# A change to a kernel

A Trainium2 kernel in raw Bass. Each change is traced through the code before it is run; then its result is given, and at the end why.

## The inputs

From the reference program:

~~~python
kernel_name = 'mk_prb_d1_jaxref_r8_8d8976'
~~~

The reference program's inputs, by name, type and shape:

~~~text
L0_attn_x: float32 [16, 256, 128]
L0_attn_Wq: float32 [1024, 128]
L0_attn_Wk: float32 [1024, 128]
L0_attn_Wv: float32 [1024, 128]
L0_attn_Wa: float32 [1024, 128]
L0_attn_ba: float32 [1024]
L0_attn_Wb: float32 [16, 128]
L0_attn_bb: float32 [16]
L0_attn_Wg: float32 [16, 128]
L0_attn_bg: float32 [16]
L0_attn_WaR: float32 [1024, 128]
L0_attn_baR: float32 [1024]
L0_attn_Wo: float32 [128, 1024]
L0_attn_ln_w: float32 [128]
L0_attn_ln_b: float32 [128]
L0_ffn_w1_w: float32 [512, 128]
L0_ffn_w1_s: float32 [512]
L0_ffn_w2_w: float32 [512, 128]
L0_ffn_w2_s: float32 [512]
L0_ffn_h1_w: float32 [512, 512]
L0_ffn_h1_s: float32 [512]
L0_ffn_h2_w: float32 [512, 512]
L0_ffn_h2_s: float32 [512]
L0_ffn_w3_w: float32 [128, 512]
L0_ffn_w3_s: float32 [128]
~~~

## The kernel

This version passes the check below. Parts that the changes do not touch are left out, as marked.

~~~python
import math
from contextlib import ExitStack
import numpy as np
import concourse.bass as bass
from concourse import mybir
F32 = mybir.dt.float32
I32 = mybir.dt.int32
ALU = mybir.AluOpType
ACT = mybir.ActivationFunctionType
AX = mybir.AxisListType
P = 128
B, T, DM = 16, 256, 128
# ... lines 13 to 16 left out
QD = H // 4
NQ = B * QD
LAST = NQ - 1
C = 64
NCH = T // C
SUB = 32
MID = SUB // 2 - 1
BASE = 16
NM = 2 * NCH * 2
RING = 4
EPS = 1e-5
NORM_MIN2 = 1e-24
NORM_SHIFT = 20
# ... lines 30 to 36 stand in the diff
M_ID, M_BD, M_TRI, M_Z0, M_Z1 = 0, 128, 256, 448, 480
NCONST = 512
SEMAPHORES = {
    "ld_const": "constants loaded", "ld_x": "x loaded", "ld_ffn": "FFN weights and scales loaded",
    "ld_small": "norm's affine, beta's, gamma's and the decays' biases, beta's and gamma's weights loaded",
    "dve_link": "VectorE's last step of the norms", "x_ready": "centred rows", "xc_sq": "their squares",
    "stat_ready": "variances", "rstd_sq": "deviations", "xn_ready": "first norm", "norm_done": "second norm",
    "xnT_ps": "four norm tiles turned in PSUM", "xnT_sb": "they are in SBUF",
    "bg_ps": "512 tokens of beta's and gamma's products", "bg_ready": "beta and gamma of 512 tokens in SBUF",
    "bg_out": "their table in DRAM", "nba": "negated decay biases",
    "up_ps": "up and gate products of 128 hidden units", "silu_sb": "silu of the gate", "h1_sb": "hidden layer 1",
    "g1_ps": "products of layer 2", "g1_sb": "their gelu", "g2_ps": "products of layer 3", "g2_sb": "their gelu",
# ... lines 49 to 55 stand in the diff
    "cl_s": "S's held in range", "cl_r": "R's held in range", "ls_sb": "log decays of S", "lr_sb": "log decays of R",
    "n2_cl": "squared norms held above the floor", "rn_ln": "their logarithms", "rn_sb": "one over the norms",
    "kn": "normed k", "cum": "running sums of log decays within a chunk (2)", "dm": "sums from the anchors",
    "dfar": "first halves' sums from the second anchor, and second anchor to chunk's end", "vt_sb": "v in SBUF",
    "e_rel": "decays from the anchor", "e_k": "decays to the anchor", "e_full": "decays from the chunk's begin, and of the chunk",
    "kb": "k times beta and gamma", "kdiag": "K^ of the own half", "kfar": "K^ of the first half for the second",
    "kk": "k's operands", "kq": "all operands of the products", "kf": "k against the state", "ea1": "one over S's gate", "kfull": "operands against the state",
    "kend": "k decayed to the chunk's end", "kT_ps": "turned in PSUM (2)", "kT_sb": "turned in SBUF (2)",
# ... lines 64 to 70 stand in the diff
    "ss_ps": "S's update (3)", "ss_sb": "S after the chunk (3)", "sp_ps": "predictions (4)", "sr_sub": "v less prediction (4)", "r_sb": "clipped (4)",
    "rw_ps": "what R foretells (3)", "rw_sb": "right-hand side (3)", "ry_ps": "solved (4)", "ry_sb": "in SBUF (4)",
    "rs_ps": "R's update (3)", "rs_sb": "R after the chunk (3)", "o_ps": "outputs in PSUM", "o_sb": "in SBUF",
    "out_ps": "output projection in PSUM", "acc_in": "the batch's rows of acc in SBUF", "acc_add": "projection added", "stored": "output in DRAM",
}
def constant_tiles():
    r = np.arange(P)[:, None]
    c = np.arange(P)[None, :]
    out = np.zeros((P, NCONST), np.float32)
# ... lines 80 to 82 left out
    for kind, strict in enumerate((1, 0, 1)):
        out[:, M_TRI + kind * C:M_TRI + (kind + 1) * C] = s + strict <= t
    for i in range(2):
        out[:, M_Z0 + i * BASE:M_Z0 + (i + 1) * BASE] = (r // SUB % 2 == i) & (r % SUB < BASE)
    out[:, M_Z1:M_Z1 + SUB] = r % C < SUB
    return out
def delta_rule_layer(nc, x, win, woT, wbg_in, bbg_in, nb_in, lnw, lnb,
                     w1T, w2T, h1T, h2T, w3T, s1, s2, sh1, sh2, s3, consts, out):
    ctx = ExitStack()
    with ctx:
        def sb(name, cols, dt=F32, rows=P):
# ... lines 94 to 104 left out
        def v3(ap, a):
            return ap.rearrange("p (a c) -> p a c", a=a)
# ... lines 107 to 130 left out
        with ExitStack() as pb:
            def sbb(name, cols, rows=P):
                return pb.enter_context(nc.sbuf_tensor(name, [rows, cols], F32))
# ... lines 134 to 138 left out
            rst = sbb("rst", 2 * T)
            q = sbb("q", 2 * T)
            ksq = sbb("ksq", 2 * T)
            n2 = sbb("n2", 2 * T)
            kn = sbb("kn", 2 * T)
            ea = sbb("ea", 4 * T)
            ea1 = sbb("ea1", 2 * (T - C))
            dk = sbb("dk", 4 * T + 2 * T + NM)
            cum = sbb("cum", 4 * T)
            erel = sbb("erel", 4 * T)
            ek = sbb("ek", 4 * T + 2 * T + NM)
            efull = sbb("efull", 4 * (T - C))
            beta = sbb("beta", 4 * T)
            kb = sbb("kb", 4 * T)
            Kt = sbb("Kt", NM * 96)
            kend = sbb("kend", 4 * (T - C))
            kq = sbb("kq", 5 * 2 * T)
            KQF = ring("KQF", RING, 5 * 2 * (T - C))
            dec = ring("dec", RING, NM)
            vt = ring("vt", RING, 2 * T)
            kendT = ring("kendT", RING, 4 * (T - C))
# ... lines 160 to 169 stand in the diff
            P1 = sbb("P1", NM * SUB)
            Sst = ring("Sst", 2, P)
            Rst = ring("Rst", 2, P)
            wS = ring("wS", 2, P)
            yS = ring("yS", 2, P)
            wR = ring("wR", 2, P)
            yR = ring("yR", 2, P)
            rS = ring("rS", 2, P)
# ... lines 178 to 185 stand in the diff
        hd = [slice(h * DH, (h + 1) * DH) for h in range(2)]
        def kqf(n, kind, p, c):
            o = (kind * 2 + p) * (T - C) + (c - 1) * C
            return KQF[n % RING][:, o:o + C]
        def prod(n, y, c, p, kind):
            o = ((c * 2 + p) * (3 - y) + kind) * C
            return (AS, AR)[y][n % 3][:, o:o + C]
        def zf(n, y, c, p):
            m = y * 2 * NCH + c * 2 + p
            return Zf[n % 2][:, m * C:(m + 1) * C]
        def pc(t, p):
            return t[:, p * DH:(p + 1) * DH]
        def on(n):
            return 0 <= n <= LAST
        def need(eng, name, value):
            if value > 0:
                eng.wait_ge(s[name], value)
        @block.sync
        def _(sp):
# ... lines 205 to 213 left out
            sp.dma_start(v3(hw1[:, :], 4), h1T.rearrange("(k p) n -> p k n", p=P)).then_inc(s["ld_ffn"], 16)
            sp.dma_start(v3(hw2[:, :], 4), h2T.rearrange("(k p) n -> p k n", p=P)).then_inc(s["ld_ffn"], 16)
            sp.dma_start(v3(w3[:, :], 4), w3T.rearrange("(k p) n -> p k n", p=P)).then_inc(s["ld_ffn"], 16)
            for i, w in enumerate((s1, s2, sh1, sh2)):
                sp.dma_start(sc[:, 4 * i:4 * i + 4], w).then_inc(s["ld_ffn"], 16)
            sp.dma_start(s3b[:, :], s3.partition_broadcast(P)).then_inc(s["ld_ffn"], 16)
            sp.wait_ge(s["bg_ready"], 8)
            sp.dma_start(beta_dram, btab[0:2 * H, :]).then_inc(s["bg_out"], 16)
            sp.wait_ge(s["ffn_added"], GROUPS + 1)
# ... lines 223 to 229 stand in the diff
            def load_beta(n):
                need(sp, "kb", n)
                for h in range(2):
                    src = beta_dram.rearrange("(g h r) t -> g h r t", g=QD, h=2)[n % QD, h][:, (n // QD) * T:(n // QD + 1) * T]
                    sp.dma_start(v3(beta[hd[h], :], 4), src.partition_broadcast(DH)).then_inc(s["beta_in"], 16)
            def load_wo(n):
                need(sp, "out_ps", n - 1)
# ... lines 237 to 268 stand in the diff
                for j in range(2):
                    blk = slice(j * BASE, (j + 1) * BASE)
                    sp.dma_start(v3(lane_n[j * half_lanes:(j + 1) * half_lanes, :], BASE),
                                 n_dram[n % 2].rearrange("e m s t -> (e m) s t")[:, blk, blk]).then_inc(s["n_in"], 16)
# ... lines 273 to 275 left out
                sp.dma_start(rows[b % 2][:, :], acc_dram[:, b * T:(b + 1) * T]).then_inc(s["acc_in"], 16)
            def store_acc(b):
# ... lines 278 to 298 stand in the diff
        @block.tensor
        def _(pe):
            pe.wait_ge(s["ld_const"], 16)
            for norm, (src, sem, val) in enumerate(((xc, s["xn_ready"], 1), (sq, s["norm_done"], 1))):
                pe.wait_ge(sem, val)
                for gr in range(8):
                    if norm:
                        pe.wait_ge(s["xnT_sb"], gr + 1)
                    for j in range(4):
                        n = 4 * gr + j
                        ins = pe.transpose(bank[gr][:, j * P:(j + 1) * P], src[:, n * P:(n + 1) * P], ident)
# ... lines 310 to 362 left out
            def project_a(n):
                need(pe, "q_sb", n + 1)
                for p in range(2):
                    ins = pe.matmul(PA1[:, p * T:(p + 1) * T], wcol(2, p), xh(n), start=True, stop=True)
                ins.then_inc(s["a_ps"], 1)
            def norms(n):
                need(pe, "k_sq", n + 1)
                need(pe, "er_sb", n + 1)
                pe.matmul(PA1[:, :], cst[:, M_BD:M_BD + P], ksq[:, :], start=True, stop=True).then_inc(s["n2_ps"], 1)
            def project_r(n):
                need(pe, "ea_sb", n + 1)
                for p in range(2):
                    ins = pe.matmul(PA1[:, p * T:(p + 1) * T], wcol(3, p), xh(n), start=True, stop=True)
                ins.then_inc(s["r_ps"], 1)
            def project_v(n):
                need(pe, "n2_cl", n + 1)
                for c in range(NCH):
                    for h in range(2):
                        ins = pe.matmul(PA1[hd[h], c * P:(c + 1) * P], xh(n)[:, c * C:(c + 1) * C], wt[:, 4 * 256 + h * P:4 * 256 + (h + 1) * P],
                                        start=True, stop=True)
                ins.then_inc(s["v_ps"], 1)
            def turn_kend(n):
                need(pe, "kend", n + 1)
                need(pe, "kn", min(n + 2, NQ))
                need(pe, "vt_sb", min(n + 2, NQ))
                for y in range(2):
                    for m in range(6):
                        for h in range(2):
                            ins = pe.matmul((PA0, PA1)[y][hd[h], m * DH:(m + 1) * DH], kend[hd[h], (y * 6 + m) * C:(y * 6 + m + 1) * C],
                                            ident[hd[h], hd[h]], start=True, stop=True)
                    ins.then_inc(s["kT_ps"], 1)
            def products(n, g):
                y, chunks = (0, (g,)) if g < NCH else (1, (2 * (g - NCH), 2 * (g - NCH) + 1))
                kinds, kq_first = (3, 0) if y == 0 else (2, 3)
                dst = (PR0, PR1)[g % 2]
                need(pe, "kq", n + 1)
                need(pe, "kdiag", n + 1)
                need(pe, "kfar", n + 1)
                need(pe, "pr_sb", OPS * n + g - 1)
                for ci, c in enumerate(chunks):
                    for p in range(2):
                        m = (y * 2 + p) * NCH + c
                        o = (ci * 2 + p) * kinds * C
                        for i in range(2):
                            for h in range(2):
                                rhs = v3(kq[hd[h], :], 5)[:, kq_first:kq_first + kinds, p * T + c * C + i * SUB:p * T + c * C + (i + 1) * SUB]
                                ins = pe.matmul(v3(dst[hd[h], o:o + kinds * C], kinds)[:, :, i * SUB:(i + 1) * SUB],
# ... lines 410 to 416 stand in the diff
                for y in range(2):
                    for c in range(NCH):
                        for p in range(2):
                            m = y * 2 * NCH + c * 2 + p
# ... lines 421 to 430 stand in the diff
                        o = m * C + e % 2 * SUB + BASE
                        ins = pe.matmul(IV[e * SUB:e * SUB + BASE, 256 + m * BASE:256 + (m + 1) * BASE], P0[r, m * BASE:(m + 1) * BASE],
                                        Zf[n % 2][r, o:o + BASE], start=True, stop=True)
                ins.then_inc(s["zd0"], 1)
            def level1_nx(n):
                need(pe, "xc", n + 1)
                for y in range(2):
                    for c in range(NCH):
                        for p in range(2):
                            m = y * 2 * NCH + c * 2 + p
                            for h in range(2):
                                r, t = slice(h * C, h * C + SUB), slice(h * C + SUB, (h + 1) * C)
                                ins = pe.matmul(IV[t, m * SUB:(m + 1) * SUB], prod(n, y, c, p, 0)[r, SUB:C], Xc[r, m * SUB:(m + 1) * SUB],
                                                start=True, stop=True)
                ins.then_inc(s["nx1"], 1)
            def level1_zd(n):
                need(pe, "p1_sb", n + 1)
                for m in range(NM):
                    for h in range(2):
                        r, t = slice(h * C, h * C + SUB), slice(h * C + SUB, (h + 1) * C)
                        ins = pe.matmul(IV[r, m * SUB:(m + 1) * SUB], P1[t, m * SUB:(m + 1) * SUB], Zf[n % 2][t, m * C + SUB:(m + 1) * C],
# ... lines 452 to 495 left out
            def s_p(n, c):
# ... lines 497 to 507 left out
            def r_w(n, c):
                need(pe, "rs_sb", 3 * n + c)
                need(pe, "ry_sb", 4 * n + c)
                for p in range(2):
                    for h in range(2):
                        ins = pe.matmul(pc(RB, p)[hd[h], :], kqf(n, KF_R, p, c)[hd[h], :], pc(Rst[c % 2], p)[hd[h], :], start=True, stop=True)
                ins.then_inc(s["rw_ps"], 1)
            def r_y(n, c):
# ... lines 516 to 525 left out
                ins.then_inc(s["ry_ps"], 1)
# ... lines 527 to 534 left out
            def r_o(n, c):
# ... lines 536 to 546 left out
            def project_out(n):
                need(pe, "o_sb", n + 1)
                need(pe, "wo_loaded", (n + 1) * 16)
# ... lines 550 to 556 left out
            def body(k):
                a, b, l, d, e = on(k + 3), on(k + 2), on(k + 1), on(k), on(k - 1)
# ... lines 559 to 642 stand in the diff
        def _(dve):
            chain = [0]
# ... lines 645 to 657 left out
            for i, (src, cen, dst) in enumerate(((xa, xc, xc), (xc, sq, sq))):
                link(dve.tensor_reduce(mean, n3(src), axis=AX.X, op=ALU.add))
                link(dve.tensor_scalar(mean, mean, 1.0 / DM, None, ALU.mult))
                dve.tensor_tensor(n3(cen), n3(src), bc(mean), ALU.subtract).then_inc(s["x_ready"], 1)
# ... lines 662 to 665 left out
                dve.tensor_scalar(var, var, 1.0 / DM, None, ALU.mult).then_inc(s["stat_ready"], 1)
                dve.wait_ge(s["rstd_sq"], i + 1)
                link(dve.reciprocal(rstd, std))
                dve.tensor_tensor(n3(dst), n3(cen), bc(rstd), ALU.mult).then_inc(s["xn_ready"] if i == 0 else s["norm_done"], 1)
# ... lines 670 to 672 left out
            dve.tensor_scalar(nba[:, :], nba[:, :], -1.0, None, ALU.mult).then_inc(s["nba"], 1)
# ... lines 674 to 676 left out
            with dve.Fori(0, GROUPS) as gi:
                for o in range(4):
                    dve.wait_ge(s["silu_sb"], gi * 4 + o + 1)
                    dve.scalar_tensor_tensor(out=hA[:, o * FFN_TOK:(o + 1) * FFN_TOK], in0=bank[2 * (o % 2) + 1][:, :], scalar=sc[:, 4 + o:5 + o],
                                             in1=silu[:, o * FFN_TOK:(o + 1) * FFN_TOK], op0=ALU.mult, op1=ALU.mult).then_inc(s["h1_sb"], 1)
                dve.wait_ge(s["down_ps"], gi + 1)
                dve.tensor_tensor(v3(dn[:, :], 4), v3(bank[4][:, :], 4), s3b[:, :].unsqueeze(1).to_broadcast([P, 4, DM]), ALU.mult).then_inc(s["down_used"], 1)
# ... lines 684 to 697 left out
            def clamp_s(n):
                need(dve, "ea_sb", n + 1)
                dve.tensor_scalar(ea[:, 0:2 * T], ea[:, 0:2 * T], EXP_MAX, None, ALU.min).then_inc(s["cl_s"], 1)
            def clamp_r(n):
                need(dve, "er_sb", n + 1)
                dve.tensor_scalar(ea[:, 2 * T:], ea[:, 2 * T:], EXP_MAX, None, ALU.min).then_inc(s["cl_r"], 1)
            def clamp_norms(n):
                need(dve, "n2_ps", n + 1)
                need(dve, "kn", n)
                dve.tensor_scalar(n2[:, :], PA1[:, :], NORM_MIN2, None, ALU.max).then_inc(s["n2_cl"], 1)
            def norm_k(n):
                need(dve, "rn_sb", n + 1)
                need(dve, "kfull", n)
                dve.tensor_tensor(kn[:, :], PA0[:, :], n2[:, :], ALU.mult).then_inc(s["kn"], 1)
            def running_sums(n, y):
                need(dve, ("ls_sb", "lr_sb")[y], n + 1)
                if y == 0:
                    need(dve, "e_full", n)
                    need(dve, "dfar", n)
                o = slice(y * 2 * T, (y + 1) * 2 * T)
                dve.tensor_tensor_scan(cum[:, o], rst[:, :], dk[:, o], 0.0, ALU.mult, ALU.add).then_inc(s["cum"], 1)
            def from_anchors(n):
                need(dve, "cum", 2 * n + 2)
                cv = cum[:, :].rearrange("p (g t) -> p g t", t=SUB)
                dve.tensor_tensor(dk[:, 0:4 * T].rearrange("p (g t) -> p g t", t=SUB), cv,
                                  cv[:, :, MID:MID + 1].to_broadcast([P, 2 * NM, SUB]), ALU.subtract).then_inc(s["dm"], 1)
            def both(t):
                return t[:, :].unsqueeze(1).to_broadcast([P, 2, 2 * T])
            def scale_k(n):
                need(dve, "kn", n + 1)
                need(dve, "beta_in", (n + 1) * 32)
                need(dve, "kfar", n)
                dve.tensor_tensor(v3(kb[:, :], 2), v3(beta[:, :], 2), both(kn), ALU.mult).then_inc(s["kb"], 1)
            def own_half(n):
                need(dve, "e_k", n + 1)
                need(dve, "kb", n + 1)
# ... lines 734 to 748 stand in the diff
                src = (PR0, PR1)[g % 2]
                if g < NCH:
                    dst, kinds, reps = AS[n % 3][:, g * 6 * C:(g + 1) * 6 * C], 3, 2
                else:
# ... lines 753 to 761 stand in the diff
                dve.copy_predicated(zv, mask, src).then_inc(s["z0"], 1)
            def turn_level0(n):
                need(dve, "z0", n + 1)
                need(dve, "nx1", n)
                dve.transpose(v3(Xc[:, :], NM), v3(Zf[n % 2][:, :], NM)[:, :, 0:SUB]).then_inc(s["xc"], 1)
            def level1(n):
                need(dve, "zd1", n + 1)
                mask = cst[:, M_Z1:M_Z1 + SUB].bitcast(I32).unsqueeze(1).to_broadcast([P, NM, SUB])
                dve.copy_predicated(v3(Zf[n % 2][:, :], NM)[:, :, SUB:], mask, v3(IV[:, :], NM)).then_inc(s["z1"], 1)
            def s_right(n, c):
                need(dve, "sw_ps", 3 * n + c)
                dve.tensor_tensor(wS[c % 2][:, :], vt[n % RING][:, c * P:(c + 1) * P], SB[:, 0:P], ALU.subtract).then_inc(s["sw_sb"], 1)
            def s_state(n, c):
# ... lines 775 to 777 left out
                else:
                    need(dve, "ss_sb", 3 * n + c)
                    need(dve, "e_full", n + 1)
                    for p in range(2):
                        ins = dve.scalar_tensor_tensor(out=pc(Sst[(c + 1) % 2], p), in0=pc(Sst[c % 2], p), scalar=dec[n % RING][:, p * NCH + c:p * NCH + c + 1],
                                                       in1=SB[:, 2 * P + p * DH:2 * P + (p + 1) * DH], op0=ALU.mult, op1=ALU.add)
                    ins.then_inc(s["ss_sb"], 1)
            def s_clip(n, c):
                need(dve, "sp_ps", 4 * n + c + 1)
                dve.tensor_tensor(rT[:, :], vt[n % RING][:, c * P:(c + 1) * P], SB[:, 3 * P:4 * P], ALU.subtract).then_inc(s["sr_sub"], 1)
                need(dve, "sr_sub", 4 * n + c + 1)
                dve.tensor_scalar(rS[c % 2][:, :], rT[:, :], 1.0, -1.0, ALU.min, ALU.max).then_inc(s["r_sb"], 1)
            def r_right(n, c):
                need(dve, "rw_ps", 3 * n + c)
                need(dve, "r_sb", 4 * n + c + 1)
                dve.tensor_tensor(wR[c % 2][:, :], rS[c % 2][:, :], RB[:, 0:P], ALU.subtract).then_inc(s["rw_sb"], 1)
            def r_state(n, c):
# ... lines 795 to 797 left out
                else:
                    need(dve, "rs_sb", 3 * n + c)
                    for p in range(2):
                        o = (2 + p) * NCH + c
                        ins = dve.scalar_tensor_tensor(out=pc(Rst[(c + 1) % 2], p), in0=pc(Rst[c % 2], p), scalar=dec[n % RING][:, o:o + 1],
                                                       in1=RB[:, 2 * P + p * DH:2 * P + (p + 1) * DH], op0=ALU.mult, op1=ALU.add)
                    ins.then_inc(s["rs_sb"], 1)
            def add_out(n):
                need(dve, "out_ps", n + 1)
                need(dve, "acc_in", (n // QD + 1) * 16)
                need(dve, "acc_add", n)
                t = rows[(n // QD) % 2]
# ... lines 810 to 880 stand in the diff
        def _(pool):
            def far(n):
                need(pool, "cum", 2 * n + 2)
                need(pool, "e_k", n)
                cm = v3(cum[:, :], NM)
                anchor = cm[:, :, SUB + MID:SUB + MID + 1]
                pool.tensor_tensor(v3(dk[:, 4 * T:6 * T], NM), cm[:, :, 0:SUB], anchor.to_broadcast([P, NM, SUB]), ALU.subtract)
                pool.tensor_tensor(v3(dk[:, 6 * T:], NM), anchor, cm[:, :, C - 1:C], ALU.subtract).then_inc(s["dfar"], 1)
            def against_state(n):
                r = n % RING
                need(pool, "e_full", n + 1)
                need(pool, "kn", n + 1)
# ... lines 893 to 895 left out
                kv = v4(KQF[r][:, :], 5, 2)
                ef = v4(efull[:, :], 2, 2)
                def late(t):
                    return v3(t[:, :], 2)[:, :, C:].unsqueeze(1).to_broadcast([P, 2, 2, T - C])
                pool.tensor_tensor(kv[:, KF_S:KF_R + 1:3], ef, late(kn), ALU.mult).then_inc(s["kf"], 1)
                pool.tensor_tensor(kv[:, QF_S:QF_R + 1:3], ef, late(q), ALU.mult)
                pool.tensor_scalar(v3(ea1[:, :], 2), v3(ea[:, 0:2 * T], 2)[:, :, C:], 1.0, None, ALU.add).then_inc(s["ea1"], 1)
                need(pool, "kf", n + 1)
                need(pool, "ea1", n + 1)
                pool.tensor_tensor(kv[:, KP_S], v3(ea1[:, :], 2), kv[:, KF_S], ALU.mult).then_inc(s["kfull"], 1)
            def far_half(n):
                need(pool, "e_k", n + 1)
                need(pool, "kb", n + 1)
                need(pool, "pr_ps", OPS * n)
                need(pool, "kend", n)
                pool.tensor_tensor(v3(Kt[:, :], NM)[:, :, SUB:2 * SUB], v3(ek[:, 4 * T:6 * T], NM), v3(kb[:, :], NM)[:, :, 0:SUB], ALU.mult).then_inc(s["kfar"], 1)
            def to_end(n):
# ... lines 913 to 915 left out
                pool.tensor_tensor(v4(kend[:, :], 4, 3), v4(Kt[:, :], 4, NCH)[:, :, 0:3, SUB:],
                                   v3(ek[:, 6 * T:], 4)[:, :, 0:3].unsqueeze(3).to_broadcast([P, 4, 3, C]), ALU.mult).then_inc(s["kend"], 1)
# ... lines 918 to 927 stand in the diff
                    need(pool, "lane_step", done + 2 * m + 1)
                    pool.tensor_tensor(tv, lane_n[:, m * BASE + m + 1:(m + 1) * BASE].unsqueeze(2).to_broadcast([L, rows, m + 1]),
# ... lines 930 to 937 stand in the diff
                if on(k + 3):
                    far(k + 3)
                    against_state(k + 3)
                    far_half(k + 3)
# ... lines 942 to 948 stand in the diff
            pool.memset(lane_id[:, 0:BASE * BASE:BASE + 1], 1.0)
            pool.drain().then_inc(s["ready"], 1)
# ... lines 951 to 954 left out
        def _(act):
            def stats(i, src, dst):
                act.wait_ge(s["x_ready"], i + 1)
                act.activation(dst[:, :], src[:, :], ACT.Square).then_inc(s["xc_sq"], 1)
# ... lines 959 to 986 left out
            def squares(n):
                need(act, "k_ps", n + 1)
                act.activation(ksq[:, :], PA0[:, :], ACT.Square).then_inc(s["k_sq"], 1)
# ... lines 990 to 994 left out
            def gate(n, y):
                need(act, ("a_ps", "r_ps")[y], n + 1)
                if y == 0:
                    need(act, "kq", n)
                    need(act, "kfull", n)
                for p in range(2):
                    col = (n % QD) * 4 + y * 2 + p
                    ins = act.activation(ea[:, (y * 2 + p) * T:(y * 2 + p + 1) * T], PA1[:, p * T:(p + 1) * T], ACT.Exp, scale=-1.0, bias=nba[:, col:col + 1])
                ins.then_inc(s[("ea_sb", "er_sb")[y]], 1)
# ... lines 1004 to 1007 left out
            def norms(n):
                need(act, "n2_cl", n + 1)
                act.activation(n2[:, :], n2[:, :], ACT.Ln, scale=float(2 ** NORM_SHIFT)).then_inc(s["rn_ln"], 1)
                need(act, "rn_ln", n + 1)
                act.activation(n2[:, :], n2[:, :], ACT.Exp, scale=-0.5, bias=small[:, 1:2]).then_inc(s["rn_sb"], 1)
# ... lines 1013 to 1016 left out
            def from_begin(n):
                need(act, "cum", 2 * n + 2)
                need(act, "kfull", n)
                need(act, "rs_sb", 3 * (n - RING + 1))
                act.activation(dec[n % RING][:, :], v3(cum[:, :], NM)[:, :, C - 1], ACT.Exp, scale=-1.0)
                act.activation(v3(efull[:, :], 4), v3(cum[:, :], 4)[:, :, C:], ACT.Exp, scale=-1.0).then_inc(s["e_full"], 1)
            def from_anchor(n):
                need(act, "dm", n + 1)
                need(act, "kq", n)
                act.activation(erel[:, :], dk[:, 0:4 * T], ACT.Exp, scale=-1.0).then_inc(s["e_rel"], 1)
            def to_anchor(n):
                need(act, "dfar", n + 1)
                need(act, "kdiag", n)
                need(act, "kend", n)
                act.activation(ek[:, :], dk[:, :], ACT.Exp).then_inc(s["e_k"], 1)
            def copy_kend(n):
                need(act, "rs_ps", 3 * (n - RING + 1))
                for y in range(2):
                    need(act, "kT_ps", 2 * n + y + 1)
                    act.activation(kendT[n % RING][:, y * 2 * (T - C):(y + 1) * 2 * (T - C)], (PA0, PA1)[y][:, 0:2 * (T - C)], ACT.Copy).then_inc(s["kT_sb"], 1)
            def level0(n):
                need(act, "nx0", n + 1)
                act.activation(P0[:, :], IV[:, 0:NM * BASE], ACT.Copy, scale=-1.0).then_inc(s["p0_sb"], 1)
# ... lines 1040 to 1042 left out
            def s_solved(n, c):
                need(act, "sy_ps", 4 * n + c + 1)
                act.activation(yS[c % 2][:, :], SB[:, P:2 * P], ACT.Copy).then_inc(s["sy_sb"], 1)
            def r_solved(n, c):
                need(act, "ry_ps", 4 * n + c + 1)
                act.activation(yR[c % 2][:, :], RB[:, P:2 * P], ACT.Copy).then_inc(s["ry_sb"], 1)
            def copy_out(n):
                need(act, "o_ps", n + 1)
                need(act, "out_ps", n)
# ... lines 1052 to 1097 stand in the diff
                body(k)
def kernel(**inputs):
    import concourse.bacc as _bacc
# ... lines 1101 to 1129 left out
~~~

## The check

Each version is built for the chip and then run in the instruction-level simulator with its race detector on. The run must end, and the outputs must be finite and agree with the reference within bounds. A version can fail by a data race, a semaphore race, a deadlock, NaN or inf, wrong values, a read of memory that it has not written, or a refusal by the build. The simulator fills memory that was never written with NaN and refuses most reads of bytes that still belong to an earlier tile.

## Change 1, to the kernel above

~~~diff
--- before.py
+++ after.py
@@ -30,7 +30,7 @@
 EXP_MAX = 180.0
 FFN_TOK = 512
 GROUPS = B * T // FFN_TOK
-LANE_STEPS = 2 * (BASE - 1) + 2
+LANE_STEPS = 2 * (BASE - 1) + 1
 OPS = 6
 WCOLS = 5 * 256
 KF_S, QF_S, KP_S, KF_R, QF_R = range(5)
@@ -49,7 +49,7 @@
     "down_ps": "down products", "down_used": "they are scaled", "ffn_added": "acc holds them (one more than groups)",
     "acc_init": "acc starts as x + norm(x)", "acc_out": "acc in DRAM",
     "zeroed": "GpSimd's zeros", "ready": "buffers of attention hold their zeros (VectorE, GpSimd)",
-    "x_zeroed": "x1_dram holds zeros",
+    "x_zeroed": "x_dram holds zeros",
     "w_loaded": "projection weights", "wo_loaded": "rows of Wo", "beta_in": "beta and gamma of the quad on all partitions (2 DMAs)",
     "k_ps": "k in PSUM", "q_ps": "q in PSUM", "a_ps": "S's decay gate in PSUM", "n2_ps": "squared norms", "r_ps": "R's decay gate in PSUM",
     "v_ps": "v in PSUM, tokens on partitions", "k_sq": "squares of k", "q_sb": "q in SBUF", "ea_sb": "exp(-z) of S", "er_sb": "exp(-z) of R",
@@ -64,7 +64,7 @@
     "pr_ps": "products in PSUM (6 a quad)", "pr_sb": "masked in SBUF (6 a quad)",
     "n_out": "N's diagonal blocks in DRAM (8 DMAs a quad)", "n_in": "one block a lane (2 DMAs)",
     "lane_step": "GpSimd's steps of the substitution (LANE_STEPS a quad)",
-    "x_out": "inverses of 16 in DRAM (3 DMAs)", "x_in": "on their blocks (8 DMAs)",
+    "x_out": "inverses of 16 in DRAM (2 DMAs)", "x_in": "on their blocks (4 DMAs)", "zt": "turned",
     "nx0": "N X in PSUM, level 0", "p0_sb": "negated in SBUF", "zd0": "times Z in PSUM", "z0": "Z's 32-blocks complete",
     "xc": "turned", "nx1": "N X in PSUM, level 1", "p1_sb": "negated in SBUF", "zd1": "times Z in PSUM", "z1": "Z complete",
     "sw_ps": "what S foretells (3)", "sw_sb": "right-hand side (3)", "sy_ps": "solved (4)", "sy_sb": "in SBUF (4)",
@@ -160,10 +160,10 @@
             AS = ring("AS", 3, NCH * 2 * 3 * C)
             AR = ring("AR", 3, NCH * 2 * 2 * C)
             lane_n = sbb("lane_n", BASE * BASE)
-            lane_x = sbb("lane_x", 2 * BASE * BASE)
+            lane_x = sbb("lane_x", BASE * BASE)
             lane_t = sbb("lane_t", 64)
             lane_id = sbb("lane_id", BASE * BASE)
-            XE = sbb("XE", NM * BASE)
+            XF = sbb("XF", NM * C)
             Zf = ring("Zf", 2, NM * C)
             P0 = sbb("P0", NM * BASE)
             Xc = sbb("Xc", NM * SUB)
@@ -178,8 +178,7 @@
             rT = sbb("rT", P)
             oS = sbb("oS", 2 * T)
         n_dram = nc.dram_tensor("n_dram", (2, 4, NM, SUB, SUB), F32).ap()
-        x0_dram = nc.dram_tensor("x0_dram", (2, 4, NM, BASE, BASE), F32).ap()
-        x1_dram = nc.dram_tensor("x1_dram", (2, 4, NM, SUB, SUB), F32).ap()
+        x_dram = nc.dram_tensor("x_dram", (2, 4, NM, SUB, SUB), F32).ap()
         beta_dram = nc.dram_tensor("beta_dram", (2 * H, B * T), F32).ap()
         acc_dram = nc.dram_tensor("acc_dram", (P, B * T), F32).ap()
         PA0, PA1, PR0, PR1, IV, SB, RB, OB = bank
@@ -223,7 +222,7 @@
             sp.dma_start(acc_dram, acc[:, :]).then_inc(s["acc_out"], 16)
             sp.wait_ge(s["bg_out"], 16)
             sp.wait_ge(s["ready"], 2)
-            sp.dma_start(x1_dram.rearrange("r e m a b -> (r e m) (a b)"), Zf[0][:, :]).then_inc(s["x_zeroed"], 16)
+            sp.dma_start(x_dram.rearrange("r e m a b -> (r e m) (a b)"), XF[:, :]).then_inc(s["x_zeroed"], 16)
             def load_weights(n):
                 need(sp, "v_ps", n)
                 sp.dma_start(wt[:, :], win[(n % QD) * P:(n % QD + 1) * P, :]).then_inc(s["w_loaded"], 16)
@@ -237,32 +236,29 @@
                 sp.dma_start(v3(wo[n % 2][:, :], 2), woT[(n % QD) * 2 * P:(n % QD + 1) * 2 * P, :].rearrange("(p r) m -> r p m", p=2)).then_inc(s["wo_loaded"], 16)
             def lanes_out(n):
                 need(sp, "lane_step", (n + 1) * LANE_STEPS)
-                need(sp, "x_in", (n - 1) * 8 * 16)
+                need(sp, "x_in", (n - 1) * 4 * 16)
                 if n == 0:
                     sp.wait_ge(s["x_zeroed"], 16)
                 half_lanes = 4 * NM
-                sp.dma_start(x0_dram[n % 2].rearrange("e m a b -> (e m) (a b)"), lane_x[0:half_lanes, 0:BASE * BASE]).then_inc(s["x_out"], 16)
                 for j in range(2):
                     blk = slice(j * BASE, (j + 1) * BASE)
-                    sp.dma_start(x1_dram[n % 2].rearrange("e m a b -> (e m) a b")[:, blk, blk],
-                                 lane_x[j * half_lanes:(j + 1) * half_lanes, BASE * BASE:].rearrange("p (a b) -> p a b", a=BASE)).then_inc(s["x_out"], 16)
-                need(sp, "x_out", (n + 1) * 3 * 16)
+                    sp.dma_start(x_dram[n % 2].rearrange("e m a b -> (e m) a b")[:, blk, blk],
+                                 v3(lane_x[j * half_lanes:(j + 1) * half_lanes, :], BASE)).then_inc(s["x_out"], 16)
+                need(sp, "x_out", (n + 1) * 2 * 16)
                 need(sp, "nx0", n)
-                need(sp, "ry_ps", 4 * (n - 1))
-                for e in range(4):
-                    sp.dma_start(v3(XE[e * SUB:e * SUB + BASE, :], NM), x0_dram[n % 2, e].rearrange("m a b -> a m b")).then_inc(s["x_in"], 16)
                 for e in range(4):
                     i = e % 2
-                    sp.dma_start(v3(Zf[n % 2][e * SUB:(e + 1) * SUB, :], NM)[:, :, i * SUB:(i + 1) * SUB],
-                                 x1_dram[n % 2, e].rearrange("m a b -> a m b")).then_inc(s["x_in"], 16)
-            def lanes_in(n):
-                need(sp, "pr_sb", OPS * (n + 1))
-                need(sp, "n_in", (n - 1) * 2 * 16)
+                    sp.dma_start(v3(XF[e * SUB:(e + 1) * SUB, :], NM)[:, :, i * SUB:(i + 1) * SUB],
+                                 x_dram[n % 2, e].rearrange("m a b -> a m b")).then_inc(s["x_in"], 16)
+            def blocks_out(n, y):
+                need(sp, "pr_sb", OPS * n + (NCH, OPS)[y])
+                if y == 0:
+                    need(sp, "n_in", (n - 1) * 2 * 16)
                 for e in range(4):
                     quad, cols = slice(e * SUB, (e + 1) * SUB), slice(e % 2 * SUB, (e % 2 + 1) * SUB)
-                    for y, A in enumerate((AS, AR)):
-                        src = A[n % 3][quad, :].rearrange("p (m k t) -> p m k t", m=2 * NCH, t=C)[:, :, 0, cols]
-                        sp.dma_start(n_dram[n % 2, e, y * 2 * NCH:(y + 1) * 2 * NCH].rearrange("m s t -> s m t"), src).then_inc(s["n_out"], 16)
+                    src = (AS, AR)[y][n % 3][quad, :].rearrange("p (m k t) -> p m k t", m=2 * NCH, t=C)[:, :, 0, cols]
+                    sp.dma_start(n_dram[n % 2, e, y * 2 * NCH:(y + 1) * 2 * NCH].rearrange("m s t -> s m t"), src).then_inc(s["n_out"], 16)
+            def lanes_in(n):
                 need(sp, "n_out", (n + 1) * 8 * 16)
                 need(sp, "lane_step", n * LANE_STEPS)
                 half_lanes = 4 * NM
@@ -278,21 +274,23 @@
                 need(sp, "acc_add", QD * (b + 1))
                 sp.dma_start(out[b * T:(b + 1) * T, :].rearrange("(n p) m -> p n m", p=P), v3(rows[b % 2][:, :], 2)).then_inc(s["stored"], 16)
             def body(k):
-                if on(k + 3):
-                    load_beta(k + 3)
+                if on(k + 1):
+                    lanes_out(k + 1)
                 if on(k):
                     load_wo(k)
                     if k % QD == 0:
                         load_acc(k // QD)
-                if on(k + 1):
-                    lanes_out(k + 1)
+                if on(k + 2):
+                    blocks_out(k + 2, 0)
+                    blocks_out(k + 2, 1)
+                    lanes_in(k + 2)
                 if on(k + 4):
                     load_weights(k + 4)
-                if on(k + 2):
-                    lanes_in(k + 2)
+                    load_beta(k + 4)
                 if on(k - 1) and (k - 1) % QD == QD - 1:
                     store_acc((k - 1) // QD)
             load_weights(0)
+            load_beta(0)
             for k in range(-3, LAST + 2):
                 body(k)
             sp.wait_ge(s["stored"], B * 16)
@@ -410,7 +408,7 @@
                                                 Kt[hd[h], m * 96 + i * SUB:m * 96 + i * SUB + C], rhs, start=True, stop=True)
                 ins.then_inc(s["pr_ps"], 1)
             def level0_nx(n):
-                need(pe, "x_in", (n + 1) * 8 * 16)
+                need(pe, "x_in", (n + 1) * 4 * 16)
                 need(pe, "pr_sb", OPS * (n + 1))
                 need(pe, "z1", n)
                 need(pe, "acc_add", n - 1)
@@ -421,10 +419,11 @@
                             for e in range(4):
                                 r = slice(e * SUB, (e + 1) * SUB)
                                 ins = pe.matmul(IV[r, m * BASE:(m + 1) * BASE], prod(n, y, c, p, 0)[r, e % 2 * SUB:(e % 2 + 1) * SUB],
-                                                XE[r, m * BASE:(m + 1) * BASE], start=True, stop=True)
+                                                XF[r, m * C + e % 2 * SUB:m * C + e % 2 * SUB + BASE], start=True, stop=True)
                 ins.then_inc(s["nx0"], 1)
             def level0_zd(n):
                 need(pe, "p0_sb", n + 1)
+                need(pe, "zt", n + 1)
                 for m in range(NM):
                     for e in range(4):
                         r = slice(e * SUB, (e + 1) * SUB)
@@ -559,84 +558,84 @@
                 if a:
                     project_kq(k + 3)
                 if e:
-                    project_out(k - 1)
+                    r_o(k - 1, 3)
                 if d:
                     s_y(k, 0)
                 if b:
                     products(k + 2, 0)
+                if a:
+                    project_a(k + 3)
                 if d:
                     s_s(k, 0)
                     s_o(k, 0)
-                if a:
-                    project_a(k + 3)
+                if b:
+                    products(k + 2, 1)
+                if a:
+                    project_r(k + 3)
                 if d:
                     s_p(k, 0)
                 if b:
-                    products(k + 2, 1)
+                    products(k + 2, 2)
                 if d:
                     s_w(k, 1)
                     r_y(k, 0)
-                if a:
-                    project_r(k + 3)
-                if b:
-                    products(k + 2, 2)
+                if b:
+                    products(k + 2, 3)
+                if a:
+                    norms(k + 3)
                 if d:
                     s_y(k, 1)
                     r_s(k, 0)
                     r_o(k, 0)
-                if a:
-                    norms(k + 3)
+                if b:
+                    products(k + 2, 4)
                 if d:
                     s_s(k, 1)
                     s_o(k, 1)
                 if b:
-                    products(k + 2, 3)
+                    products(k + 2, 5)
                 if d:
                     s_p(k, 1)
                     r_w(k, 1)
-                if a:
-                    project_v(k + 3)
+                if e:
+                    project_out(k - 1)
                 if d:
                     s_w(k, 2)
                     r_y(k, 1)
-                if l:
-                    level0_nx(k + 1)
+                if a:
+                    project_v(k + 3)
                 if d:
                     s_y(k, 2)
                     r_s(k, 1)
                     r_o(k, 1)
-                if b:
-                    products(k + 2, 4)
+                if l:
+                    level0_nx(k + 1)
                 if d:
                     s_s(k, 2)
                     s_o(k, 2)
+                    s_p(k, 2)
+                    r_w(k, 2)
                 if l:
                     level0_zd(k + 1)
                 if d:
-                    s_p(k, 2)
-                    r_w(k, 2)
-                if b:
-                    products(k + 2, 5)
-                if d:
                     s_w(k, 3)
                     r_y(k, 2)
-                if l:
-                    level1_nx(k + 1)
+                if b:
+                    turn_kend(k + 2)
                 if d:
                     s_y(k, 3)
                     r_s(k, 2)
                     r_o(k, 2)
-                if b:
-                    turn_kend(k + 2)
+                if l:
+                    level1_nx(k + 1)
                 if d:
                     s_o(k, 3)
+                    s_p(k, 3)
+                    r_w(k, 3)
                 if l:
                     level1_zd(k + 1)
                 if d:
-                    s_p(k, 3)
-                    r_w(k, 3)
                     r_y(k, 3)
-                    r_o(k, 3)
             for k in range(-3, LAST + 2):
                 body(k)
         @block.vector
@@ -734,15 +733,17 @@
                 need(dve, "pr_ps", OPS * n)
                 need(dve, "kend", n)
                 dve.tensor_tensor(v4(Kt[:, :], NM, 3)[:, :, 0:3:2, :], v4(ek[:, 0:4 * T], NM, 2), v4(kb[:, :], NM, 2), ALU.mult).then_inc(s["kdiag"], 1)
-            def operands(n):
-                kv = v3(kq[:, :], 5)
+            def operands_k(n):
                 need(dve, "e_rel", n + 1)
                 need(dve, "kn", n + 1)
                 need(dve, "pr_ps", OPS * n)
-                dve.tensor_tensor(kv[:, 0:4:3, :], v3(erel[:, :], 2), both(kn), ALU.mult).then_inc(s["kk"], 1)
+                dve.tensor_tensor(v3(kq[:, :], 5)[:, 0:4:3, :], v3(erel[:, :], 2), both(kn), ALU.mult).then_inc(s["kk"], 1)
+            def operands_q(n):
                 need(dve, "q_sb", n + 1)
-                dve.tensor_tensor(kv[:, 1:5:3, :], v3(erel[:, :], 2), both(q), ALU.mult)
+                dve.tensor_tensor(v3(kq[:, :], 5)[:, 1:5:3, :], v3(erel[:, :], 2), both(q), ALU.mult)
+            def operands_prev(n):
                 need(dve, "kk", n + 1)
+                kv = v3(kq[:, :], 5)
                 dve.scalar_tensor_tensor(out=kv[:, 2], in0=ea[:, 0:2 * T], scalar=1.0, in1=kv[:, 0], op0=ALU.add, op1=ALU.mult).then_inc(s["kq"], 1)
             def mask_products(n, g):
                 need(dve, "pr_ps", OPS * n + g + 1)
@@ -753,9 +754,13 @@
                     dst, kinds, reps = AR[n % 3][:, (g - NCH) * 8 * C:(g - NCH + 1) * 8 * C], 2, 4
                 mask = cst[:, M_TRI:M_TRI + kinds * C].bitcast(I32).unsqueeze(1).to_broadcast([P, reps, kinds * C])
                 dve.copy_predicated(v3(dst, reps), mask, v3(src[:, 0:reps * kinds * C], reps)).then_inc(s["pr_sb"], 1)
+            def turn_inverse(n):
+                need(dve, "x_in", (n + 1) * 4 * 16)
+                need(dve, "ry_ps", 4 * (n - 1))
+                dve.transpose(Zf[n % 2][:, :], XF[:, :]).then_inc(s["zt"], 1)
             def level0(n):
                 need(dve, "zd0", n + 1)
-                need(dve, "x_in", (n + 1) * 8 * 16)
+                need(dve, "zt", n + 1)
                 mask = v3(cst[:, M_Z0:M_Z0 + SUB].bitcast(I32), 2).unsqueeze(1).to_broadcast([P, NM, 2, BASE])
                 src = v3(IV[:, 256:512], NM).unsqueeze(2).to_broadcast([P, NM, 2, BASE])
                 zv = Zf[n % 2][:, :].rearrange("p (m i e t) -> p m i e t", m=NM, i=2, e=2)[:, :, :, 1, :]
@@ -810,71 +815,79 @@
                 dve.tensor_tensor(t[:, :], t[:, :], IV[:, 0:T], ALU.add).then_inc(s["acc_add"], 1)
             def body(k):
                 a, b, l, d, e = on(k + 3), on(k + 2), on(k + 1), on(k), on(k - 1)
+                if b:
+                    mask_products(k + 2, 0)
+                if a:
+                    clamp_s(k + 3)
+                if d:
+                    s_state(k, 0)
+                if b:
+                    mask_products(k + 2, 1)
+                if d:
+                    s_clip(k, 0)
+                if a:
+                    clamp_r(k + 3)
+                if b:
+                    mask_products(k + 2, 2)
+                if d:
+                    s_right(k, 1)
+                if b:
+                    mask_products(k + 2, 3)
+                if a:
+                    running_sums(k + 3, 0)
+                    clamp_norms(k + 3)
+                if d:
+                    r_state(k, 0)
+                if a:
+                    running_sums(k + 3, 1)
+                if b:
+                    mask_products(k + 2, 4)
+                if d:
+                    s_state(k, 1)
+                if b:
+                    mask_products(k + 2, 5)
+                if a:
+                    from_anchors(k + 3)
+                if d:
+                    s_clip(k, 1)
+                    r_right(k, 1)
+                if a:
+                    norm_k(k + 3)
                 if e:
                     add_out(k - 1)
-                if b:
-                    mask_products(k + 2, 0)
-                if d:
-                    s_state(k, 0)
-                    s_clip(k, 0)
-                if a:
-                    clamp_s(k + 3)
-                if b:
-                    mask_products(k + 2, 1)
-                if d:
-                    s_right(k, 1)
-                if a:
-                    clamp_r(k + 3)
-                if d:
-                    r_state(k, 0)
-                if b:
-                    mask_products(k + 2, 2)
-                if d:
-                    s_state(k, 1)
-                if a:
-                    clamp_norms(k + 3)
-                if b:
-                    mask_products(k + 2, 3)
-                if d:
-                    s_clip(k, 1)
-                    r_right(k, 1)
-                if a:
-                    running_sums(k + 3, 0)
                 if d:
                     s_right(k, 2)
-                if a:
-                    running_sums(k + 3, 1)
+                if l:
+                    turn_inverse(k + 1)
                 if d:
                     r_state(k, 1)
                 if a:
-                    norm_k(k + 3)
-                    from_anchors(k + 3)
+                    scale_k(k + 3)
                 if d:
                     s_state(k, 2)
-                if b:
-                    mask_products(k + 2, 4)
+                if a:
+                    own_half(k + 3)
+                if d:
+                    s_clip(k, 2)
+                    r_right(k, 2)
+                if a:
+                    operands_k(k + 3)
                 if l:
                     level0(k + 1)
                     turn_level0(k + 1)
                 if d:
-                    s_clip(k, 2)
-                    r_right(k, 2)
                     s_right(k, 3)
                 if a:
-                    scale_k(k + 3)
-                if b:
-                    mask_products(k + 2, 5)
-                if a:
-                    own_half(k + 3)
+                    operands_q(k + 3)
                 if d:
                     r_state(k, 2)
                 if a:
-                    operands(k + 3)
+                    operands_prev(k + 3)
+                if d:
+                    s_clip(k, 3)
+                    r_right(k, 3)
                 if l:
                     level1(k + 1)
-                if d:
-                    s_clip(k, 3)
-                    r_right(k, 3)
             for k in range(-3, LAST + 2):
                 body(k)
         @block.gpsimd
@@ -918,10 +931,10 @@
             def small_inverses(n):
                 L = P
                 done = n * LANE_STEPS
-                need(pool, "x_out", n * 3 * 16)
-                pool.tensor_copy(lane_x[:, 0:BASE * BASE], lane_id[:, :]).then_inc(s["lane_step"], 1)
+                need(pool, "x_out", n * 2 * 16)
+                pool.tensor_copy(lane_x[:, :], lane_id[:, :]).then_inc(s["lane_step"], 1)
                 need(pool, "n_in", (n + 1) * 2 * 16)
-                xv = lane_x[:, 0:BASE * BASE].rearrange("p (t j) -> p t j", t=BASE)
+                xv = v3(lane_x[:, :], BASE)
                 for m in range(BASE - 1):
                     rows = BASE - 1 - m
                     tv = lane_t[:, 0:rows * (m + 1)].rearrange("p (t j) -> p t j", t=rows)
@@ -930,8 +943,6 @@
                                        xv[:, m, 0:m + 1].unsqueeze(1).to_broadcast([L, rows, m + 1]), ALU.mult).then_inc(s["lane_step"], 1)
                     need(pool, "lane_step", done + 2 * m + 2)
                     pool.tensor_tensor(xv[:, m + 1:, 0:m + 1], xv[:, m + 1:, 0:m + 1], tv, ALU.subtract).then_inc(s["lane_step"], 1)
-                need(pool, "lane_step", done + LANE_STEPS - 1)
-                pool.tensor_copy(lane_x[:, BASE * BASE:].rearrange("p (j t) -> p t j", t=BASE), xv).then_inc(s["lane_step"], 1)
             def body(k):
                 if on(k + 1):
                     small_inverses(k + 1)
@@ -942,7 +953,7 @@
                     to_end(k + 3)
             pool.wait_ge(s["ffn_added"], GROUPS + 1)
             pool.wait_ge(s["acc_out"], 16)
-            for t in [lane_id, XE] + Zf:
+            for t in [lane_id, XF]:
                 pool.memset(t[:, :], 0.0)
             pool.drain().then_inc(s["zeroed"], 1)
             pool.wait_ge(s["zeroed"], 2)
@@ -1052,46 +1063,46 @@
                 act.activation(oS[:, :].rearrange("p (r c t) -> p c r t", r=2, c=NCH), v4(OB[:, :], NCH, 2), ACT.Copy).then_inc(s["o_sb"], 1)
             def body(k):
                 a, b, l, d, e = on(k + 3), on(k + 2), on(k + 1), on(k), on(k - 1)
+                if a:
+                    squares(k + 3)
                 if e:
                     copy_out(k - 1)
                 if a:
-                    squares(k + 3)
                     copy_q(k + 3)
                 if d:
                     s_solved(k, 0)
                 if a:
                     gate(k + 3, 0)
+                    gate(k + 3, 1)
                 if d:
                     r_solved(k, 0)
-                if a:
-                    gate(k + 3, 1)
-                if d:
-                    s_solved(k, 1)
                 if a:
                     log_decay(k + 3, 0)
                     log_decay(k + 3, 1)
                 if d:
+                    s_solved(k, 1)
+                if a:
+                    norms(k + 3)
+                    from_begin(k + 3)
+                if d:
                     r_solved(k, 1)
                 if a:
-                    norms(k + 3)
+                    from_anchor(k + 3)
+                if d:
+                    s_solved(k, 2)
+                if a:
+                    to_anchor(k + 3)
                     copy_v(k + 3)
-                if a:
-                    from_begin(k + 3)
                 if l:
                     level0(k + 1)
                 if d:
-                    s_solved(k, 2)
-                if a:
-                    from_anchor(k + 3)
-                    to_anchor(k + 3)
-                if d:
                     r_solved(k, 2)
+                if b:
+                    copy_kend(k + 2)
+                if d:
+                    s_solved(k, 3)
                 if l:
                     level1(k + 1)
-                if d:
-                    s_solved(k, 3)
-                if b:
-                    copy_kend(k + 2)
                 if d:
                     r_solved(k, 3)
             for k in range(-3, LAST + 2):
~~~

### Trace

1. The hunks, in order.
   - LANE_STEPS goes from 32 to 31.
   - The semaphore table gains `zt`; x_out counts 2 DMAs and x_in 4.
   - lane_x is halved, XE (256 columns) becomes XF (1024 columns), and x0_dram and x1_dram become x_dram.
   - The zeroing DMA reads XF instead of Zf[0].
   - lanes_out fills XF; lanes_in is split into blocks_out and lanes_in; the SP body is reordered and load_beta moves one quad earlier.
   - level0_nx reads XF and level0_zd waits on `zt`.
   - The PE order changes, with r_o(k-1,3) moved into the next body.
   - On VectorE, operands is split in three, turn_inverse is new, level0 waits on `zt`, and the body is reordered.
   - Pool drops its transposing copy and memsets only lane_id and XF. The ACT body is reordered.

2. LANE_STEPS: one copy plus 15 trips of two gives 31. The last subtract brings lane_step to (n+1)*31, which lanes_out awaits. The constant agrees.

3. Shapes and values. NM = 2*4*2 = 16, so XF is [128, 1024]; x_dram's "(r e m) (a b)" is 2*4*16 = 128 rows by 32*32 = 1024, equal to XF. lanes_out writes the two 16-blocks on each diagonal, and the off-diagonal blocks keep zeros. The old XE had rows 16–31 of each quadrant zero. The new operand `XF[r, m * C + e % 2 * SUB:... + BASE]` has zeros there too, from x_dram's zeroed corner. The removed Pool copy swapped t and j; `dve.transpose(Zf[n % 2][:, :], XF[:, :])` now does that swap in 32x32 blocks, VectorE's block size by the Trainium skill's VectorE page. The values hold.

4. Is anything read before it is written? Zf lost its memset, but the transpose writes all 1024 columns. XF's untouched halves come from the Pool memset, then `ready`, then SP, so x_in carries that order to PE and VectorE. The zeroing DMA's read of XF finishes before the first fill because n == 0 waits on `x_zeroed`. lane_x and XF together grow by 2 KiB per partition; the total cannot be formed from the printed lines.

5. Counts on shared DMA semaphores. `need(sp, "x_in", (n - 1) * 4 * 16)` could be met by quad n-1's DMAs if these were issued before quad n-2's ended. lanes_out(n-1) issues only after nx0 >= n-1, and level0_nx(n-2) itself waited for x_in (n-1)*64. For n_in (n-1)*32 in blocks_out(n,0), lanes_out(n-1) ran just before in the same SP body and waited for lane_step n*31, which implies n_in n*32. No ambiguity remains in either.

6. load_beta(k+4) waits for kb k+4, from scale_k(k+3) in VectorE body k. That needs beta_in (k+4)*32, issued in SP body k-1, or by load_beta(0) before the loop for the first trip k=-3. scale_k also stands behind turn_inverse(k+1), whose x_in comes from lanes_out(k+1) at the head of SP body k. No cycle appears there.

7. Compute orders in body k. mask_products 0 to 3 precede running_sums, and PE's products(5) needs only mask 3. add_out(k-1) precedes turn_inverse, and level0_nx(k+1) needs acc_add k, which add_out(k-1) gives. level0_zd needs `zt` and p0_sb, both reached without anything PE does later. turn_kend(k+2) precedes s_y(k,3), and ACT's copy_kend precedes s_solved(k,3). The printed waits make no cycle.

8. Does moving r_o(k-1,3) expose a ring? AR[(k+2)%3] is the slot it reads, but mask_products(k+2,4) waits for products(k+2,4), later on PE. KQF[(k+3)%4] is rewritten after e_full k+4, which needs cum, lr_sb, er_sb and then project_r(k+3), also later on PE. PE matmuls complete in program order by the Trainium skill's TensorE page, so both are ordered.

9. XF is a single buffer with two readers: PE's level0_nx and VectorE's turn_inverse. lanes_out(n) overwrites it after lane_step (n+1)*31, x_in (n-1)*64, x_out (n+1)*32 and `need(sp, "nx0", n)`. No line there names `zt`. Does another wait order turn_inverse(n-1) before the overwrite?

10. Middle trip n: SP body n-2 ends with load_beta(n+2), waiting for kb n+2. scale_k(n+1) gives it in VectorE body n-2, after turn_inverse(n-1) on the same in-order engine. For n=1, load_beta(3) in body -1 waits for scale_k(2), behind turn_inverse(0). The steady state is covered, by a wait meant for beta.

11. The tail, n = LAST: SP body LAST-2 has `on(k + 4)` false, so neither load_weights nor load_beta runs. For n = LAST-1 Pool still helps, since far_half(LAST) waits for kb LAST+1 ahead of small_inverses(LAST-1). For n = LAST, Pool body LAST-2 has no far_half, so that path is gone too.

12. Remaining paths for n = LAST. blocks_out(LAST) needs mask_products(LAST,5), which stands before turn_inverse(LAST-1) in VectorE body LAST-2. lanes_in needs only n_out and lane_step LAST*31. small_inverses(LAST) needs x_out and n_in. nx0 = LAST comes from level0_nx(LAST-1); its acc_add LAST-2 comes from add_out(LAST-3), also before turn_inverse, and its z1 comes from the body before. PE's r_w(k,2), which needs r_state(k,1) after turn_inverse, stands after level0_nx. load_wo(LAST-2) needs only an older out_ps. load_acc's hidden waits cannot be read, but rows of acc give no evident link to `zt`.

13. So the four XF DMAs of quad LAST can write while nothing has made SP learn that turn_inverse(LAST-1) finished reading XF. Pool's 31 steps usually take longer, but that is timing, not an order. The Trainium skill's overview says the engines run in parallel and synchronize only through semaphores.

14. Weighing: values, counts and the wait graph hold. The fault met first is a write-after-read on XF in the last quad, between SP's DMA and VectorE's transpose, invisible in the steady state. A detector that follows semaphore order should report it; one that looks only at actual overlap in time would let it through. The forecast is a data race.

Verdict before the run: it fails with a data race (chance of passing: 27 in 100).

### Result

The version failed with a data race.

~~~text
RaceCondition: Single-core race (core 0)
WRITE(XF) without proper synchronization with prior op READ(XF) which is DVE instruction #3012, but this WRITE is only synchronized with DVE instructions through #3011. The current op is SDMA packets on HWDGE queue of SP (qSPDynamicHW) engines 0,1,2,3,4,5,6,7,8,9,10,11,12,13,14,15 (#1325 on engine 0).
Prior Instruction I-45806 : DVE StreamTranspose wait:S[ry_ps]>=244 out=[dt.float32@Zf0_set:[[1024, 128], [1, 1024]]] in=[dt.float32@XF_set:[[1024, 128], [1, 1024]]]  update:S[zt]++1
Current Instruction I-2183 :  SP DMACopy wait:S[nx0]>=63 out=[dt.float32@XF_set:[[1024, 32], [64, 16], [1, 32]]] in=[dt.float32@x_dram_set+65536:[[32, 32], [1024, 16], [1, 32]]] queue=qSPDynamicHW mode=Copy oob_is_err=True cce_op=AluOpType.bypass single_packet=False ant_dge_precooked=True  update:S[x_in]+=16
~~~

## Trying a fix

Steps 9 to 13 found it. `S[nx0]>=63` makes the DMACopy that of lanes_out(63); `S[ry_ps]>=244`, 4 * 61, makes the StreamTranspose turn_inverse(62). SP knows VectorE through #3011, one short of transpose #3012. A wait for `zt` n beside `nx0` supplies the missing order directly.

~~~diff
--- before.py
+++ after.py
@@ -247,4 +247,5 @@
                 need(sp, "x_out", (n + 1) * 2 * 16)
                 need(sp, "nx0", n)
+                need(sp, "zt", n)
                 for e in range(4):
                     i = e % 2
~~~

With `zt` at n, turn_inverse(n-1) has read XF before any of the four DMAs refills it, the tail included. That transpose needs x_in n * 64 from the previous SP body, and VectorE's printed steps before it need no later SP load, so no cycle is seen. No memory or increment is added. The remaining risk is a fault hidden behind the race, in the last quads' left-out waits or in the final values; a pass is expected. Chance of passing: 88 in 100.

The patched version failed with a semaphore race.

~~~text
SemaphoreRace: PE (I-38449) waits for semaphore $133 wo_loaded >= 1008, which can be met by SP (I-2251) (incremented it to 1008) and also by SP (I-2253) (incremented it to 1024): on hardware the wait may pass after either.
~~~

### A second try, on top of the first

The run no longer reports the XF race; another fault it hid now shows. `wo_loaded >= 1008` is project_out(62)'s wait, 63 * 16. The increments to 1008 and 1024 belong to load_wo(62) and load_wo(63). load_wo(63) waits only for `out_ps` 62, from project_out(61), so its increment is ordered neither after that wait nor after load_wo(62)'s increments. The change moved lanes_out(k+1) ahead of load_wo(k). Formerly lanes_out(63), with its x_out wait on later DMAs, stood between the last two loads. Now body 62 has no blocks_out, lanes_in or load_beta left after load_wo(62), and body 63 no lanes_out. A wait in load_wo for the earlier loads orders each increment after those that project_out counts.

~~~diff
--- before.py
+++ after.py
@@ -233,4 +233,5 @@
                     sp.dma_start(v3(beta[hd[h], :], 4), src.partition_broadcast(DH)).then_inc(s["beta_in"], 16)
             def load_wo(n):
+                need(sp, "wo_loaded", n * 16)
                 need(sp, "out_ps", n - 1)
                 sp.dma_start(v3(wo[n % 2][:, :], 2), woT[(n % QD) * 2 * P:(n % QD + 1) * 2 * P, :].rearrange("(p r) m -> r p m", p=2)).then_inc(s["wo_loaded"], 16)
~~~

Before load_wo(n) is issued, all n earlier loads have landed, so its increment follows every increment that project_out(n-1) counts. SP's own wait is unambiguous, since it issues the next load only afterwards. The awaited DMA is already issued and waits on nothing further, so no cycle arises. The printed waits on beta_in, w_loaded, x_in and n_in stay separated through their consumers. Left-out waits in the tail are the remaining risk; a pass is expected. Chance of passing: 87 in 100.

The patched version passed the check.

The run confirms that both waits together pass; the run of the first patch had already shown that `zt` alone ends the XF report. The `wo_loaded` line was never run without it, nor the patched version on a chip. The patch cures both faults. By the printed lines the `wo_loaded` wait gives up one overlap, between the last two loads of Wo. "The printed waits on beta_in, w_loaded" is false for `w_loaded`: no printed line waits on it, so that was a guess.

## Why change 1 failed

Each refill of XF must be ordered after every read of the old contents. The new transpose on VectorE signals only `zt`, which `lanes_out` did not await, and in the last quad no other chain of waits stood in for it. The deciding rule is the one step 13 cites: engines run in parallel, ordered only by semaphores. A chip could therefore overwrite XF under a late transpose and spoil Zf. How likely that is was not run.

In the earlier passing kernel only PE read XE. VectorE did transpose the DMA-filled Zf in `turn_level0`, but Zf had two slots, and SP's waits on `nx0` and `ry_ps` guarded the XE and Zf loads.

The second fault has its own rule. An increment that a wait for at least a count did not count is safe when it is ordered after that wait, or after the increments that the wait counted. Ordered after neither, it can help to meet the count before the intended load of Wo has landed.

The trace in hindsight. The forecast of a data race was right. Step 9 found that no line of `lanes_out` names `zt`, step 10 found the accidental `kb` order, and steps 11 and 12 showed it gone for `n = LAST`.

Step 14's "values, counts and the wait graph hold" was too wide: step 5 tested `x_in` and `n_in` but not `wo_loaded`, whose count was ambiguous at the same tail. Values and waits did hold in the patched version. Step 12's remark on `load_acc` rested on left-out lines, and step 13's "usually take longer" on no measurement. The result settles step 14's doubt: the detector follows semaphore order.

To carry over. When a change adds a reader to a buffer that a DMA or another engine refills, check that each refill is ordered after that read, by a wait on the reader's own semaphore or through another chain of waits. Where the order comes through another load's wait, run the last trips, in which `on(...)` switches that load off. Do the same for every DMA semaphore whose successive loads are kept apart only by other loads' waits, above all where the change reorders the queue.
